# A change to a kernel

A Trainium2 kernel in Tile. Each change is traced through the code before it is run; then its result is given, and at the end why.

## The inputs

The reference program's inputs, by name, type and shape:

~~~text
x: float32 [32, 64, 512]
cond_2048: float32 [32, 512]
L0_cond_W_ih: float32 [512, 1536]
L0_cond_W_hh: float32 [512, 1536]
L0_cond_b_ih: float32 [1536]
L0_cond_b_hh: float32 [1536]
L0_attn_gamma: float32 [512]
L0_attn_Wq: float32 [512, 2048]
L0_attn_Wkv: float32 [512, 256]
L0_attn_Wo: float32 [2048, 512]
L0_cond2_coupling: float32 [512, 512]
L0_cond2_bias: float32 [512]
L0_ffn_w_gate: float32 [1408, 512]
L0_ffn_w_up: float32 [1408, 512]
L0_ffn_w_down: float32 [512, 1408]
L0_ffn_up_reorder_index: int32 [512]
L0_ffn_down_reorder_index: int32 [1408]
~~~

## The kernel

This version passes the check below. Parts that the changes do not touch are left out, as marked.

~~~python
import heapq
import itertools
from contextlib import ExitStack
import concourse.bass as bass
import concourse.tile as tile
from concourse import mybir
from concourse._compat import with_exitstack
F16 = mybir.dt.float16
F32 = mybir.dt.float32
BF16 = mybir.dt.bfloat16
I32 = mybir.dt.int32
AF = mybir.ActivationFunctionType
ALU = mybir.AluOpType
AX = mybir.AxisListType
PSUM = bass.MemoryType.PSUM
DRAM = bass.MemoryType.DRAM
P = 128
NB = 32
TB = 8
NT = NB * TB
D = 512
KC = D // P
H = 16
FF = 1408
FC = FF // P
WS = 256.0
IWS = 1.0 / WS
DT, EPS_F, ALPHA, BETA, CLAMP = 0.01, 0.08, 0.7, 0.8, 20.0
EXPO = 0x7F800000
FLOOR8 = 2.0**-6
ROUND8 = 1.5 * 2.0**20
class Plan:
    LAG = {"PE": 200.0, "V": 145.0, "S": 170.0, "G": 160.0, "SY": 0.0}
    OWN = {"PE": 0.0, "V": 130.0, "S": 145.0, "G": 105.0, "SY": 0.0}
    GROUP = 260.0
    TURNS = 8
    def __init__(self, tc):
        self.tc, self.ops, self.wr, self.rd, self.psum = tc, [], {}, {}, {}
        self.masks = {}
        self.group = None
    def region(self, ap):
        dims, size = ap.ap, ap.nbytes() // ap.size()
        key = (ap.tensor.name, ap.offset, dims, size)
        if key not in self.masks:
# ... lines 45 to 61 left out
    def touch(self, i, ap, wr, pre):
# ... lines 63 to 85 left out
        else:
            readers.setdefault(r, []).append(i)
    def add(self, eng, cost, call, out, ins, late=0.0, more=()):
        g = self.group
        if eng == "PE" and g and self.ops and self.ops[-1] is g and g["eng"] == "PE" and g["out"] == out.tensor.name \
# ... lines 91 to 104 left out
        op["pre"].discard(i)
    def place(self, pre, post, key):
        ops = self.ops
        wait = [len(p) for p in pre]
        ready, begin = [0.0] * len(ops), [0.0] * len(ops)
        soon = {e: [] for e in self.LAG}
# ... lines 111 to 116 left out
        for _ in ops:
# ... lines 118 to 131 left out
    def order(self):
# ... lines 133 to 135 left out
        for i in reversed(range(n)):
            o = ops[i]
            tail[i] += o["cost"]
            for j in o["pre"]:
                q = ops[j]
                lag = q["late"] + (self.OWN if q["eng"] == o["eng"] else self.LAG)[q["eng"]]
                pre[i].append((j, lag))
                post[j].append((i, lag))
                tail[j] = max(tail[j], tail[i] + lag)
        key, best = [-t for t in tail], None
        for _ in range(self.TURNS):
            end, begin, done = self.place(pre, post, key)
            if best is None or end < best[0]:
                best = end, begin, done
            key = [-(begin[i] + ops[i]["cost"]) for i in range(n)]
            back, begin, _ = self.place(post, pre, key)
            key = [-(begin[i] + ops[i]["cost"]) for i in range(n)]
        for o, t in zip(ops, best[1]):
            o["t"] = t
        return best[2]
    def run(self):
        with self.tc.manual_schedule():
            for i in self.order():
                for fn, a, kw in self.ops[i]["calls"]:
                    fn(*a, **kw)
class Space:
    def __init__(self, tile):
        self.base, self.pos, self.tags = tile, 0, {}
    def view(self, at, shape, dt):
        size = 2 if dt in (F16, BF16) else 4
        n = 1
        for d in shape[1:]:
            n *= d
        v = (self.base if dt == F32 else self.base.bitcast(dt))[:shape[0], at // size:at // size + n]
        names = "abcdef"[:len(shape) - 1]
        return v.rearrange(f"p ({' '.join(names)}) -> p {' '.join(names)}", **dict(zip(names, shape[1:]))), n * size
    def tile(self, shape, dt, name, tag=None, bufs=1):
        if tag is None or tag not in self.tags:
            at = []
            for _ in range(bufs):
                at.append(self.pos)
                self.pos += -(-self.view(0, shape, dt)[1] // 32) * 32
            assert self.pos <= 4 * self.base.shape[1], (name, self.pos)
            if tag is None:
                return self.view(at[0], shape, dt)[0]
            self.tags[tag] = [0, at, self.pos - at[-1]]
        t = self.tags[tag]
        t[0] += 1
        v, n = self.view(t[1][t[0] % len(t[1])], shape, dt)
        assert n <= t[2], name
        return v
class Engine:
    def __init__(self, plan, key, real):
        self.plan, self.key, self.real = plan, key, real
    def __getattr__(self, name):
        fn, key, plan = getattr(self.real, name), self.key, self.plan
        def call(out, *args, **kw):
            more = [kw["accum_out"]] if "accum_out" in kw else []
            ins = [getattr(a, "ap", a) if isinstance(a, bass.IndirectOffsetOnAxis) else a
                   for a in (*args, *(v for k, v in kw.items() if k != "accum_out"))]
            ins = [a for a in ins if isinstance(a, bass.AP)]
            n = out.size() // out.shape[0]
            late = 0.0
            if key == "PE":
                cost = max(25.0, 0.4375 * n)
                if ins[0].dtype == F32:
                    cost = max(213.0, 4 * cost)
                    cost = 4 * 0.4375 * max(n, 128)
            elif key == "V":
                n = max(n, ins[0].size() // ins[0].shape[0]) if ins else n
                sb = out.space != PSUM and all(a.space != PSUM for a in ins)
                cost = 68.0 + n * (6.5 if name == "reciprocal" else
                                   0.52 if sb and name in ("tensor_scalar", "tensor_copy", "memset") else 1.04)
                if any(a.size() == a.shape[0] for a in ins[1:]):
                    cost += 61.0
            elif key == "S":
                cost = (51.0 if ins[0].space == PSUM else 94.0) + 0.833 * n + (93.0 if len(ins) > 1 else 0.0)
            elif key == "G":
                if "dma" in name:
                    cost, late = 1040.0, 3000.0
                else:
                    cost = 148.0 + n * (2.1 if name == "tensor_tensor" else 0.94)
            else:
                cost, late = 560.0, 1600.0 + out.nbytes() / 150.0
            plan.add(key, cost, (fn, (out, *args), kw), out, ins, late, more)
        return call
@with_exitstack
def fused(ctx: ExitStack, tc: tile.TileContext, x, cond, wih, whh, bih, bhh, gamma,
# ... lines 224 to 226 left out
    V, S, G, PE, SY = (Engine(plan, k, e) for k, e in (
        ("V", nc.vector), ("S", nc.scalar), ("G", nc.gpsimd), ("PE", nc.tensor), ("SY", nc.sync)))
    NBLK = T // TB
    a_half = 0.5 * DT
    kS = a_half * IWS
    sb = ctx.enter_context(tc.tile_pool(name="sb", bufs=1))
    dram = ctx.enter_context(tc.tile_pool(name="dram", bufs=1, space=DRAM))
    psum = ctx.enter_context(tc.tile_pool(name="psum", bufs=1, space=PSUM))
    def block(name, size):
        return sb.tile([P, size // 4], F32, name=name)
    per = Space(block("per", 15 * 1024 + 128))
    keep = Space(block("keep", 28 * 1024))
    b_in, b_rec, b_att, b_mix = block("in", 32 * 1024 + 1024), block("rec", 33 * 1024 + 768), \
        block("att", 53 * 1024 + 256), block("mix", 45 * 1024 - 512)
    s_in, s_wo = Space(b_in), Space(b_in)
    s_rec, s_ffw = Space(b_rec), Space(b_rec)
    s_st, s_att = Space(b_att), Space(b_att)
    pa, pb = Space(b_mix), Space(b_mix)
    banks = [Space(psum.tile([P, 512], F32, name=f"bank{j}")) for j in range(8)]
    def psb_tile(j, shape=(P, 512), dt=F32):
        return banks[j].view(0, shape, dt)[0]
    nb, nbanks = [0], [2]
    def bank(shape=(P, 512), dt=F32):
        nb[0] += 1
        return psb_tile((6, 7, 5)[nb[0] % nbanks[0]], shape, dt)
    id32 = per.tile([P, P], F32, name="id32")
    id16 = per.tile([P, P], F16, name="id16")
    avg = per.tile([P, P], F32, name="avg")
    ones = per.tile([P, P], F32, name="ones")
    nhalf = per.tile([P, 2], F32, name="nhalf")
    cos_s = per.tile([P, T], F32, name="cos_s")
    sin_s = per.tile([P, T], F32, name="sin_s")
    mrow = per.tile([TB, P], BF16, name="mrow")
    mcol = per.tile([TB, 8, TB], BF16, name="mcol")
    gam = per.tile([P, KC], F32, name="gam")
    gam_s = per.tile([P, KC], F32, name="gam_s")
    def constants():
        SY.dma_start(id32, ident)
        S.copy(id16, id32)
        V.memset(avg, 1.0 / D)
        V.memset(ones, 1.0)
# ... lines 268 to 270 left out
        for dst, src, tag in ((mrow, rows, "mr"), (mcol.rearrange("p j t -> p (j t)"), mask, "mc")):
            st = s_st.tile([TB, P], F32, tag=tag, name=tag, bufs=1)
            sv = st[:, :src.shape[1]]
            SY.dma_start(sv, src)
            V.tensor_copy(dst, sv)
        SY.dma_start(gam, gamma)
        V.tensor_scalar(gam_s, gam, WS, None, ALU.mult)
    xn_d = [dram.tile([P, 2, KC, NT], F16, name=f"xn_d{n}") for n in range(NBLK)]
    x1_d = [dram.tile([P, KC, NT], F32, name=f"x1_d{n}") for n in range(NBLK)]
    v_d = [dram.tile([NT, 2, P], F16, name=f"v_d{n}") for n in range(NBLK)]
    wq_d = [dram.tile([P, KC, 2, P], F16, name=f"wq_d{h}") for h in range(H)]
    wgu_d = dram.tile([P, KC, 2, FF], F16, name="wgu_d")
    wdn_d = dram.tile([P, FC, D], F16, name="wdn_d")
    wo_d = [dram.tile([P, 2, D], F16, name=f"wo_d{h}") for h in range(H)]
    wsc = per.tile([P, 3, FC], F32, name="wsc")
    wsd = per.tile([P, KC], F32, name="wsd")
    umask = per.tile([P, KC], F32, name="umask")
    wkv_s = per.tile([P, KC, 2, 2 * P], F16, name="wkv_s")
    cpl = per.tile([P, KC, 2, D], F16, name="cpl")
    def split_w(dst, src, width, scale):
        for c0 in range(0, width, 1024):
            w = min(1024, width - c0)
            st = s_st.tile([P, 1024], F32, tag="wst", name="wst", bufs=6)
            SY.dma_start(st[:, :w], src[:, c0:c0 + w])
            hi, lo = dst[:, 0, c0:c0 + w], dst[:, 1, c0:c0 + w]
            S.activation(hi, st[:, :w], AF.Copy, scale=scale)
            V.scalar_tensor_tensor(lo, st[:, :w], scale, hi, ALU.mult, ALU.subtract)
    def quant(y, tmp, dst, e1, e2):
        V.tensor_scalar(tmp.bitcast(I32), y.bitcast(I32), EXPO, None, ALU.bitwise_and)
        V.tensor_scalar(tmp, tmp, FLOOR8, ROUND8, ALU.max, ALU.mult)
        e1.tensor_tensor(y, y, tmp, ALU.add)
        e2.tensor_tensor(dst, y, tmp, ALU.subtract)
    wih_s = s_in.tile([P, KC, 2, 3 * D], F16, name="wih_s")
    whh_s = s_rec.tile([P, KC, 2, 3 * D], F16, name="whh_s")
    brow = s_st.tile([1, 4, D], F32, name="brow")
    SY.dma_start(brow[:, 0:3, :], bih.rearrange("(o g d) -> o g d", o=1, g=3))
    SY.dma_start(brow[:, 3, :], bhh.rearrange("(o g d) -> o g d", o=1, g=3)[:, 2, :])
    brow2 = s_st.tile([1, 2, D], F32, name="brow2")
    SY.dma_start(brow2, bhh.rearrange("(o g d) -> o g d", o=1, g=3)[:, 0:2, :])
    V.tensor_tensor(brow[:, 0:2, :], brow[:, 0:2, :], brow2, ALU.add)
    bhl = pa.tile([2, 4, D], F16, name="bhl")
    blo = s_st.tile([1, 4, D], F16, name="blo")
# ... lines 313 to 315 left out
    one2 = s_rec.tile([2, P], F16, name="one2")
    V.memset(one2, 1.0)
    h0 = s_rec.tile([P, KC, NB], F32, name="h0")
    SY.dma_start(h0, cond.rearrange("(k p) b -> p k b", p=P))
    def load_x(n):
        xt = s_in.tile([P, KC, NT], F32, tag="xt", name="xt", bufs=1)
        SY.dma_start(xt, x[:, n * TB:(n + 1) * TB, :].rearrange("(k p) t b -> p k (t b)", p=P))
        xs = s_in.tile([P, KC, 2, NT], F16, tag="xs", name="xs", bufs=1)
        for k in range(KC):
            S.copy(xs[:, k, 0, :], xt[:, k, :])
            G.tensor_tensor(xs[:, k, 1, :], xt[:, k, :], xs[:, k, 0, :], ALU.subtract)
        return xs
    ST = 2 * NB
    def gates_in(q, xs):
        t0 = (q % 4) * ST
        pr = psb_tile(q % 2, (P, KC, 2, 2, NB))
        pz = psb_tile(2 + q % 2, (P, KC, 2, 2, NB))
        pn = psb_tile(5, (P, KC, ST))
        for g, out in ((0, lambda m: pr[:, m, :, 0, :]), (2, lambda m: pn[:, m, :]), (1, lambda m: pz[:, m, :, 0, :])):
            for m in range(KC):
                c = (g * KC + m) * P
                PE.matmul(out(m), bhl[:, g, m * P:(m + 1) * P], one2[:, :ST],
                          start=(m == 0), stop=False, skip_group_check=True)
                for k in range(KC):
                    for i, (wl, xl) in enumerate(((0, 0), (1, 0), (0, 1))):
                        PE.matmul(out(m), wih_s[:, k, wl, c:c + P], xs[:, k, xl, t0:t0 + ST],
                                  start=False, stop=(m == KC - 1 and k == KC - 1 and i == 2), skip_group_check=True)
        gn = s_rec.tile([P, KC, ST], F32, tag="gn", name="gn", bufs=2)
        S.copy(gn, pn)
        return pr, pz, gn
    def rec_mm(out, w, mbase, hh, part, start=False):
        for m in range(KC):
            c = (mbase + m) * P
            for k in range(KC):
                if part == 0:
                    PE.matmul(out(m)[:, 1, :], w[:, k, 1, c:c + P], hh[:, k, 0, :],
                              start=(start and m == 0 and k == 0), stop=False, skip_group_check=True)
                else:
                    PE.matmul(out(m), w[:, k, 0, c:c + P], hh[:, k, :, :],
                              start=False, stop=(m == KC - 1 and k == KC - 1), skip_group_check=True)
    def gru_step(gates, hprev, hh, hs, i):
        def t4(tag, bufs=1):
            return s_rec.tile([P, KC, NB], F32, tag=tag, name=tag, bufs=bufs)
# ... lines 359 to 361 left out
        def rr(m):
            return pr[:, m, j, :, :]
        def zz(m):
            return pz[:, m, j, :, :]
        def nn_(m):
            return pn[:, m, :, :]
# ... lines 368 to 376 left out
        tr = t4("g_tr")
        r = t4("g_r")
        V.tensor_reduce(r, pr[:, :, j, :, :].rearrange("p m h b -> p m b h"), AX.X, ALU.add)
        S.activation(tr, r, AF.Tanh, scale=0.5 * IWS)
# ... lines 381 to 385 left out
        S.activation(nn, hn, AF.Tanh, scale=IWS)
# ... lines 387 to 389 left out
        S.activation(tz, z, AF.Tanh, scale=0.5 * IWS)
# ... lines 391 to 394 left out
        hh2 = s_rec.tile([P, KC, 2, NB], F16, tag="hh", name="hh", bufs=2)
# ... lines 396 to 400 left out
    def norm(n, hs):
        h2 = hs.rearrange("p k t b -> p k (t b)")
        def t1(tag):
            return pa.tile([P, NT], F32, tag=tag, name=tag, bufs=1)
        s = t1("l_s")
        G.tensor_tensor(s, h2[:, 0, :], h2[:, 1, :], ALU.add)
        G.tensor_tensor(s, s, h2[:, 2, :], ALU.add)
        G.tensor_tensor(s, s, h2[:, 3, :], ALU.add)
        pm = bank((P, 2, NT))
        PE.matmul(pm[:, 0, :], avg, s, start=True, stop=True)
        xc = pa.tile([P, KC, NT], F32, tag="l_xc", name="l_xc", bufs=1)
        for k in range(KC):
            V.tensor_tensor(xc[:, k, :], h2[:, k, :], pm[:, 0, :], ALU.subtract)
        s = t1("l_s")
        S.activation(s, xc[:, 0, :], AF.Square)
        for k in range(1, KC):
            sq = t1("l_sq")
            S.activation(sq, xc[:, k, :], AF.Square)
            G.tensor_tensor(s, s, sq, ALU.add)
        pv = bank((P, 2))
        for j in range(2):
            PE.matmul(pv[:, j:j + 1], s[:, j * P:(j + 1) * P], avg[:, 0:1], start=True, stop=True)
        va = pa.tile([P, 2], F32, tag="l_v", name="l_v", bufs=1)
        V.tensor_scalar(va, pv, 1e-5, None, ALU.add)
        G.tensor_tensor(va, va, nhalf, ALU.pow)
        pb_ = bank((P, NT))
        for j in range(2):
            PE.matmul(pb_[:, j * P:(j + 1) * P], va[:, j:j + 1].broadcast_to([P, P]), id32, start=True, stop=True)
        xn = pa.tile([P, 2, KC, NT], F16, tag="xn", name="xn", bufs=1)
        for k in range(KC):
            V.tensor_tensor(xc[:, k, :], xc[:, k, :], pb_, ALU.mult)
            src = xc[:, k, :].rearrange("p (t b) -> p b t", b=NB)
            hi = xn[:, 0, k, :].rearrange("p (b t) -> p b t", b=NB)
            lo = xn[:, 1, k, :].rearrange("p (b t) -> p b t", b=NB)
            S.copy(hi, src)
            G.tensor_tensor(lo, src, hi, ALU.subtract)
        SY.dma_start(xn_d[n], xn)
    def ffn_prep(pp):
        d32 = didx.bitcast(I32)
        dix = pp.tile([P, FC, 2], I32, name="dix")
        G.dma_start(dix, d32.rearrange("(c p w) -> p c w", p=P, w=2))
        ddx = pp.tile([P, FC, 2], I32, name="ddx")
# ... lines 443 to 445 left out
        uix = pp.tile([P, KC, 2], I32, name="uix")
        G.dma_start(uix, uidx.bitcast(I32).rearrange("(c p w) -> p c w", p=P, w=2))
        uf = pp.tile([P, KC], F32, name="uf")
        V.tensor_copy(uf, uix[:, :, 0])
        io = pp.tile([P, D], F32, tag="tm", name="io", bufs=2)
        G.iota(io, [[1, D]], base=0, channel_multiplier=0, allow_small_or_imprecise_dtypes=True)
        oh = s_st.tile([P, KC, D], F16, tag="wst", name="oh")
        for c in range(KC):
            V.tensor_scalar(oh[:, c, :], io, uf[:, c:c + 1], None, ALU.is_equal)
        one16 = pp.tile([P, P], F16, name="one16")
# ... lines 456 to 459 left out
        cnt = pp.tile([P, D], F32, name="cnt")
        V.tensor_copy(cnt, pc)
        msk = pp.tile([P, D], F32, name="msk")
# ... lines 463 to 470 left out
        for c in range(FC):
            for s, w in enumerate((wg, wu)):
                wt = pp.tile([P, D], F32, tag="wt", name="wt", bufs=2)
                G.indirect_dma_start(wt, None, w, bass.IndirectOffsetOnAxis(ap=ddx[:, c, 0:1], axis=0))
                tm = pp.tile([P, D], F32, tag="tm", name="tm", bufs=2)
                G.tensor_tensor(tm, wt, msk, ALU.mult)
                am = pp.tile([P, 1], F32, tag="am", name="am", bufs=4)
                V.tensor_reduce(am, tm, AX.X, ALU.max, apply_absolute_value=True)
                V.tensor_scalar(wsc[:, s, c:c + 1], am, 1.0 / (448.0 * 448.0), None, ALU.mult)
                rc = pp.tile([P, 1], F32, tag="rc", name="rc", bufs=4)
# ... lines 481 to 484 left out
                q16 = pp.tile([P, D], F16, tag="q16", name="q16", bufs=1)
# ... lines 486 to 489 left out
                wr = pp.tile([P, KC, P], F16, tag="wr", name="wr", bufs=1)
# ... lines 491 to 493 left out
        def wd_tile(c):
            wd = pp.tile([P, D], F32, tag="wt", name="wd", bufs=2)
            G.indirect_dma_start(wd, None, wdt, bass.IndirectOffsetOnAxis(ap=dix[:, c, 0:1], axis=0))
            return wd
        mx = pp.tile([P, D], F32, tag="tm", name="mx", bufs=2)
        mn = pp.tile([P, D], F32, tag="tm", name="mn", bufs=2)
# ... lines 500 to 506 left out
        pt = bank((P, KC, P))
        for k in range(KC):
            PE.transpose(pt[:, k, :], mx[:, k * P:(k + 1) * P], id32)
        am = pp.tile([P, KC], F32, name="amd")
        V.tensor_reduce(am, pt, AX.X, ALU.max)
        V.tensor_scalar(wsd, am, 1.0 / (448.0 * 448.0), None, ALU.mult)
        rc = pp.tile([P, KC], F32, name="rcd")
        V.reciprocal(rc, am)
        V.tensor_scalar(rc, rc, 448.0, None, ALU.mult)
        dg = pp.tile([P, KC, P], F32, tag="wt", name="dgd", bufs=2)
# ... lines 517 to 523 left out
        for c in range(FC):
            y = wd_tile(c)
            G.tensor_tensor(y, y, rcb, ALU.mult)
            tm = pp.tile([P, D], F32, tag="tm", name="tm", bufs=2)
            q16 = pp.tile([P, D], F16, tag="q16", name="q16", bufs=1)
            quant(y, tm, q16, G, G)
            SY.dma_start(wdn_d[:, c, :], q16)
            yield
        V.tensor_tensor(wsc[:, 1, :], wsc[:, 1, :], wsc[:, 0, :], ALU.mult)
        V.tensor_scalar(wsc[:, 2, :], wsc[:, 0, :], 0.5, None, ALU.mult)
        V.tensor_scalar(wsc[:, 1, :], wsc[:, 1, :], 0.5, None, ALU.mult)
    kk = keep.tile([P, 2, NB, T], F16, name="kk")
    vv = keep.tile([P, NB, 2, P], F16, name="vv")
    at2 = [keep.tile([P, 8, 2, 64], F16, name=f"at{j}") for j in range(2)]
    for a in (kk, vv, *at2):
        G.memset(a, 0.0)
    qo = s_att.tile([P, NB, 2, P], F16, name="qo")
    wo_s = s_wo.tile([P, H, 2, D], F16, name="wo_s")
    def bc_t(tab, n, m):
        return tab[:, n * TB:(n + 1) * TB].unsqueeze(1).broadcast_to([P, m, TB])
    def mm3(ps, wT, xn):
        for k in range(KC):
            for q, (wl, xl) in enumerate(((0, 0), (0, 1), (1, 0))):
                PE.matmul(ps, wT(k, wl), xn[:, xl, k, :],
                          start=(k == 0 and q == 0), stop=(k == KC - 1 and q == 2))
    def rotate(n, ps, m, hi, lo):
        r = m * NB
        p3 = ps.rearrange("p (r t) -> p r t", t=TB)
        sw = s_att.tile([P, 2 * NB, TB], F32, tag="sw", name="sw", bufs=2)[:, 0:r]
        S.copy(sw[0:64], p3[64:128])
        S.copy(sw[64:128], p3[0:64])
        t1 = s_att.tile([P, 2 * NB, TB], F32, tag="t1", name="t1", bufs=2)[:, 0:r]
        V.tensor_tensor(t1, p3, bc_t(cos_s, n, r), ALU.mult)
        G.tensor_tensor(sw, sw, bc_t(sin_s, n, r), ALU.mult)
        G.tensor_tensor(t1, t1, sw, ALU.add)
        t4 = t1.rearrange("p (m b) t -> p m b t", m=m)
        S.copy(hi, t4)
        V.tensor_tensor(lo, t4, hi, ALU.subtract)
    def attn_head(n):
        j0, jn = n * TB, (n + 1) * TB
        xn = s_att.tile([P, 2, KC, NT], F16, tag="xnb", name="xnb", bufs=1)
        SY.dma_start(xn, xn_d[n])
        pk = bank((P, NT))
        mm3(pk, lambda k, l: wkv_s[:, k, l, 0:P], xn)
        rotate(n, pk, 1, *(kk[:, l:l + 1, :, j0:jn] for l in range(2)))
        for g in range(2):
            pv = bank((P, P))
            for k in range(KC):
                for q, (xl, wl) in enumerate(((0, 0), (0, 1), (1, 0))):
                    PE.matmul(pv, xn[:, xl, k, g * P:(g + 1) * P], wkv_s[:, k, wl, P:2 * P],
                              start=(k == 0 and q == 0), stop=(k == KC - 1 and q == 2))
            vt = s_att.tile([P, 2, P], F16, tag="vt", name="vt", bufs=2)
            S.activation(vt[:, 0, :], pv, AF.Copy, scale=IWS)
            V.scalar_tensor_tensor(vt[:, 1, :], pv, IWS, vt[:, 0, :], ALU.mult, ALU.subtract)
            SY.dma_start(v_d[n][g * P:(g + 1) * P], vt)
        for dup in (0, 64):
            SY.dma_start(vv[dup + j0:dup + jn], v_d[n].rearrange("(b t) l d -> t b l d", t=TB))
        yield
        for h2 in range(H // 2):
            ps = bank((P, 2, NT))
            for j in range(2):
                wqh = s_att.tile([P, KC, 2, P], F16, tag="wqh", name="wqh", bufs=4)
                SY.dma_start(wqh, wq_d[2 * h2 + j])
                mm3(ps[:, j, :], lambda k, l: wqh[:, k, l, :], xn)
            rotate(n, ps.rearrange("p m t -> p (m t)"), 2,
                   *(qo[:, :, l, 2 * h2 * TB:2 * (h2 + 1) * TB].rearrange("p b (m t) -> p m b t", m=2)
                     for l in range(2)))
            yield
        for g in range(4):
            at = at2[g % 2]
            ps = bank((P, 8, 64))
            PE.matmul(ps[:, :, j0:jn], mrow, mcol, start=True, stop=False, skip_group_check=True)
            for j in range(8):
                b = g * 8 + j
                for q, (ql, kl) in enumerate(((0, 0), (0, 1), (1, 0))):
                    PE.matmul(ps[:, j, 0:jn], qo[:, b, ql, :], kk[:, kl, b, 0:jn],
                              start=False, stop=(j == 7 and q == 2), skip_group_check=True)
            s = s_att.tile([P, 8, 64], F32, tag="sm", name="sm", bufs=2)
            sv = s[:, :, 0:jn]
            mx = s_att.tile([P, 8], F32, tag="mx", name="mx", bufs=2)
            V.tensor_reduce(mx, ps[:, :, 0:jn], AX.X, ALU.max)
            V.tensor_scalar(mx, mx, -P ** -0.5, None, ALU.mult)
            sm = s_att.tile([P, 8], F32, tag="ss", name="ss", bufs=2)
            for j in range(8):
                S.activation(sv[:, j], ps[:, j, 0:jn], AF.Exp, bias=mx[:, j:j + 1], scale=P ** -0.5,
                             accum_out=sm[:, j:j + 1])
            V.reciprocal(sm, sm)
            G.tensor_tensor(sv, sv, sm.unsqueeze(2).broadcast_to([P, 8, jn]), ALU.mult)
            S.copy(at[:, :, 0, 0:jn], sv)
            V.tensor_tensor(at[:, :, 1, 0:jn], sv, at[:, :, 0, 0:jn], ALU.subtract)
            pt = bank((P, 8, P), F16)
            for j in range(8):
                PE.transpose(pt[:, j, :], at[:, j, :, :].rearrange("p l c -> p (l c)"), id16)
            aT = s_att.tile([P, 8, P], F16, tag="aT", name="aT", bufs=2)
            S.copy(aT, pt)
            for j4 in range(2):
                po = bank((P, 4, P))
                for j in range(4):
                    b = g * 8 + j4 * 4 + j
                    for l in range(2):
                        PE.matmul(po[:, j, :], vv[:, b, l, :], aT[:, j4 * 4 + j, :], start=(l == 0), stop=(l == 1))
                b0 = g * 8 + j4 * 4
                S.copy(qo[:, b0:b0 + 4, 0, :], po)
                V.tensor_tensor(qo[:, b0:b0 + 4, 1, :], po, qo[:, b0:b0 + 4, 0, :], ALU.subtract)
            yield
    def attn_out(n):
        j0, jn = n * TB, (n + 1) * TB
        x1 = s_att.tile([P, KC, TB, NB], F32, tag="x1", name="x1", bufs=2)
        SY.dma_start(x1, x[:, j0:jn, :].rearrange("(k p) t b -> p k t b", p=P))
        for hf in range(2):
            po = psb_tile(1 + hf, (P, KC, 4, NB))
            t0 = 4 * hf
            for h in range(H):
                for m in range(KC):
                    for q, (wl, ol) in enumerate(((0, 0), (0, 1), (1, 0))):
                        PE.matmul(po[:, m], wo_s[:, h, wl, m * P:(m + 1) * P],
                                  qo[:, :, ol, h * TB + t0:h * TB + t0 + 4].rearrange("p b t -> p t b"), start=(h == 0 and m == 0 and q == 0),
                                  stop=(h == H - 1 and m == KC - 1 and q == 2), skip_group_check=True)
            xh = x1[:, :, t0:t0 + 4, :]
            V.scalar_tensor_tensor(xh, po, IWS, xh, ALU.mult, ALU.add)
            SY.dma_start(x1_d[n][:, :, t0 * NB:(t0 + 4) * NB], xh.rearrange("p m t b -> p m (t b)"))
            for m in range(KC):
                S.activation(xh[:, m], xh[:, m], AF.Identity, bias=bsc[:, m:m + 1], scale=a_half)
        return x1
    xs = load_x(0)
    for k in range(KC):
        split_w(wih_s[:, k], wih[k * P:(k + 1) * P, :], 3 * D, WS)
# ... lines 651 to 655 left out
    hh = s_rec.tile([P, KC, 2, NB], F16, tag="hh", name="hh", bufs=2)
    V.tensor_copy(hh[:, :, 0, :], h0)
    V.tensor_tensor(hh[:, :, 1, :], h0, hh[:, :, 0, :], ALU.subtract)
    for k in range(KC):
        split_w(wkv_s[:, k], wkv[k * P:(k + 1) * P, :], 2 * P, gam_s[:, k:k + 1])
        split_w(cpl[:, k], coup[k * P:(k + 1) * P, :], D, WS)
    bsc = per.tile([P, KC], F32, name="bsc")
    SY.dma_start(bsc, fbias)
    V.tensor_scalar(bsc, bsc, -ALPHA / BETA, a_half, ALU.add, ALU.mult)
    first = attn_head(0)
    def wq_prep():
        for k in range(KC):
            for g in range(H // 4):
                st = s_st.tile([P, 4, P], F32, tag="wst", name="wst")
                SY.dma_start(st, wq[k * P:(k + 1) * P, g * 512:(g + 1) * 512].rearrange("p (h c) -> p h c", h=4))
                sp = s_st.tile([P, 4, 2, P], F16, tag="wsp", name="wsp", bufs=2)
                S.activation(sp[:, :, 0, :], st, AF.Copy, scale=gam_s[:, k:k + 1])
                V.scalar_tensor_tensor(sp[:, :, 1, :], st, gam_s[:, k:k + 1], sp[:, :, 0, :], ALU.mult, ALU.subtract)
                for h in range(4):
                    SY.dma_start(wq_d[4 * g + h][:, k], sp[:, h])
            yield
    def wo_prep():
        for h in range(H):
            st = pa.tile([P, D], F32, tag="wt", name="st")
            SY.dma_start(st, wo[h * P:(h + 1) * P, :])
            sp = pa.tile([P, 2, D], F16, tag="tm", name="sp")
            S.activation(sp[:, 0, :], st, AF.Copy, scale=WS)
            V.scalar_tensor_tensor(sp[:, 1, :], st, WS, sp[:, 0, :], ALU.mult, ALU.subtract)
            SY.dma_start(wo_d[h], sp)
            if h % 2:
                yield
    bulk = itertools.chain(wq_prep(), ffn_prep(pa), wo_prep())
    for n in range(NBLK):
        hs = pa.tile([P, KC, TB, NB], F32, tag="hs", name="hs", bufs=2)
        for i in range(TB):
            hprev, hh = gru_step(gates[i // 2 % 2], hprev, hh, hs, i)
            if i % 2 == 1:
                q = 4 * n + i // 2 + 2
                if q % 4 == 0 and q // 4 < NBLK:
                    xs = load_x(q // 4)
                if q // 4 < NBLK:
                    gates[q % 2] = gates_in(q, xs)
            if n > 0 and i % 2 == 0:
                next(first, None)
        norm(n, hs)
        for _ in range(4 if n < NBLK - 1 else 100):
            next(bulk, None)
    nbanks[0] = 3
    for _ in first:
        pass
    for h in range(0, H):
        SY.dma_start(wo_s[:, h], wo_d[h])
    wgu = s_ffw.tile([P, KC, 2, FF], F16, name="wgu")
    wdn = s_ffw.tile([P, FC, D], F16, name="wdn")
    q1 = pb.tile([P, KC, NB], F32, name="q0")
    SY.dma_start(q1, cond.rearrange("(k p) b -> p k b", p=P))
    pi = pb.tile([P, KC, NB], F32, tag="f_pi", name="pi0", bufs=2)
    V.tensor_scalar(pi, q1, -ALPHA / BETA, a_half, ALU.add, ALU.mult)
    PLO, PHI = a_half * (-CLAMP - ALPHA / BETA), a_half * (CLAMP - ALPHA / BETA)
    A_, c_ = a_half * a_half * EPS_F, a_half * EPS_F * BETA
# ... lines 716 to 723 left out
    def fhn_step(q1, pi, drv, dst):
        def t4(tag, bufs=1):
            return pb.tile([P, KC, NB], F32, tag=tag, name=tag, bufs=bufs)
        def stt(out, a, k, b, op1=ALU.add):
            V.scalar_tensor_tensor(out, a, k, b, ALU.mult, op1)
        def couple(q):
            tt = pb.tile([P, KC, 2, NB], F16, tag="f_tt", name="f_tt", bufs=2)
            S.activation(tt[:, :, 0, :], q, AF.Tanh)
            th = t4("f_th")
            S.activation(th, q, AF.Tanh)
            V.tensor_tensor(tt[:, :, 1, :], th, tt[:, :, 0, :], ALU.subtract)
            nev[0] += 1
            ps = psb_tile(0, (P, KC, 2, NB))
            rec_mm(lambda m: ps[:, m, :, :], cpl, 0, tt, 0, start=True)
            rec_mm(lambda m: ps[:, m, :, :], cpl, 0, tt, 1)
            return ps
        def local(q, f):
            s, v = t4("f_s"), t4("f_v")
            S.activation(s, q, AF.Square, scale=(f / 3.0) ** 0.5)
            V.scalar_tensor_tensor(v, s, -f, q, ALU.add, ALU.mult)
            return v
        def finish(ps, base, k, tag):
            q = t4(tag)
            stt(q, ps[:, :, 1, :], k, base)
            stt(q, ps[:, :, 0, :], k, q)
            return q
        w, r1, r2, r3, m, f, g = (t4(x) for x in ("f_w", "f_r1", "f_r2", "f_r3", "f_m", "f_f", "f_g"))
        u1, u2 = t4("f_u"), t4("f_u2")
        ps = couple(q1)
# ... lines 753 to 757 left out
        S.activation(u1, pi, AF.Copy, scale=c_)
# ... lines 759 to 765 left out
        S.activation(u2, pi, AF.Copy, scale=g0_)
        stt(g, q1, g1_, u2)
        q2 = finish(ps, b, kS, "f_q2")
        ps = couple(q2)
        v = local(q2, a_half)
        b = t4("f_b")
        G.tensor_tensor(b, r2, v, ALU.subtract)
        stt(r3, q2, -2.0 * A_, r3)
        stt(f, q2, 1.0 + 2.0 * c_ * A_, f)
        stt(g, q2, g2_, g)
        q3 = finish(ps, b, kS, "f_q3")
        ps = couple(q3)
        v = local(q3, 2.0 * a_half)
        b = t4("f_b")
        G.tensor_tensor(b, r3, v, ALU.subtract)
        stt(f, q3, 2.0 - 2.0 * A_, f)
        stt(g, q3, g3_, g)
        q4 = finish(ps, b, 2.0 * kS, "f_q4")
        ps = couple(q4)
        v = local(q4, a_half / 3.0)
        b = t4("f_b")
        G.tensor_tensor(f, f, q4, ALU.add)
        stt(b, f, 1.0 / 3.0, v, ALU.subtract)
        qn = finish(ps, b, kS / 3.0, "f_q2")
        V.tensor_scalar(dst, qn, CLAMP, -CLAMP, ALU.min, ALU.max)
        pn = t4("f_pi", 2)
        stt(g, q4, g4_, g)
        V.tensor_scalar(pn, g, PHI, PLO, ALU.min, ALU.max)
        return dst, pn
    FT = 4 * NB
    def row_max(src, tag):
        m1 = pb.tile([P, FT], F32, tag="m1", name="m1", bufs=1)
        V.tensor_reduce(m1, src.rearrange("p c t -> p t c"), AX.X, ALU.max, apply_absolute_value=True)
        pt = fbank((P, P))
        PE.transpose(pt, m1, id32)
        am = pb.tile([P, 2], F32, tag="am", name="am", bufs=2)
        V.tensor_reduce(am[:, 0:1], pt, AX.X, ALU.max)
        V.reciprocal(am[:, 1:2], am[:, 0:1])
        V.tensor_scalar(am[:, 1:2], am[:, 1:2], 448.0, None, ALU.mult)
        pb_ = fbank((P, 2, FT))
        for j in range(2):
            PE.matmul(pb_[:, j, :], am[:, j:j + 1].broadcast_to([P, P]), id32, start=True, stop=True)
        ab = pb.tile([P, 2, FT], F32, tag=f"ab{tag}", name="ab", bufs=1)
        S.copy(ab, pb_)
        return ab[:, 0, :], ab[:, 1, :]
    nf = [0]
    def fbank(shape):
        nf[0] += 1
        return psb_tile(3 + nf[0] % 2, shape)
    def ffn_tile(i, qt):
        n, o = i // 2, (i % 2) * FT
        key = n + 1 + 0.5 * (i % 2)
        x1 = pb.tile([P, KC, FT], F32, tag="x1c", name="x1c", bufs=1)
        SY.dma_start(x1, x1_d[n][:, :, o:o + FT])
        qm = pb.tile([P, KC, FT], F32, tag="tmq", name="qm", bufs=1)
        for k in range(KC):
            S.activation(qm[:, k, :], qt[:, k, :], AF.Copy, scale=umask[:, k:k + 1])
        ab, rc = row_max(qm, "x")
        qx = pb.tile([P, KC, FT], F16, tag="qx", name="qx", bufs=1)
        y = pb.tile([P, KC, FT], F32, tag="qy", name="qy", bufs=1)
        G.tensor_tensor(y, qt, rc.unsqueeze(1).broadcast_to([P, KC, FT]), ALU.mult)
        tm = pb.tile([P, KC, FT], F32, tag="tmq", name="tmq", bufs=1)
        quant(y, tm, qx, V, G)
        tt = pb.tile([P, FC, FT], F32, tag="tt", name="tt", bufs=1)
        for c0 in range(0, FC, 2):
            nc_ = min(2, FC - c0)
            ps = fbank((P, 2, 2, FT))
            for c in range(c0, c0 + nc_):
                for s in range(2):
                    for k in range(KC):
                        PE.matmul(ps[:, c - c0, s, :], wgu[:, k, s, c * P:(c + 1) * P], qx[:, k, :],
                                  start=(k == 0), stop=(k == KC - 1))
            g = pb.tile([P, 2, FT], F32, tag="g", name="g", bufs=2)
            V.tensor_tensor(g[:, 0:nc_], ps[:, 0:nc_, 0, :], ab.unsqueeze(1).broadcast_to([P, nc_, FT]), ALU.mult)
            th = pb.tile([P, 2, FT], F32, tag="th", name="th", bufs=1)
            for c in range(c0, c0 + nc_):
                S.activation(th[:, c - c0], g[:, c - c0], AF.Tanh, scale=wsc[:, 2, c:c + 1])
            V.scalar_tensor_tensor(g[:, 0:nc_], th[:, 0:nc_], 1.0, g[:, 0:nc_], ALU.add, ALU.mult)
            u = pb.tile([P, 2, FT], F32, tag="u", name="u", bufs=2)
            for c in range(c0, c0 + nc_):
                S.activation(u[:, c - c0], ps[:, c - c0, 1, :], AF.Copy, scale=wsc[:, 1, c:c + 1])
            G.tensor_tensor(tt[:, c0:c0 + nc_], u[:, 0:nc_], g[:, 0:nc_], ALU.mult)
        at_, rc = row_max(tt, "t")
        G.tensor_tensor(at_, at_, ab, ALU.mult)
        tq = pb.tile([P, FC, FT], F16, tag="tq", name="tq", bufs=1)
        for c0 in range(0, FC, 4):
            c1 = min(FC, c0 + 4)
            y = tt[:, c0:c1, :]
            V.tensor_tensor(y, y, rc.unsqueeze(1).broadcast_to([P, c1 - c0, FT]), ALU.mult)
            tm = pb.tile([P, KC, FT], F32, tag="tmq", name="tmq", bufs=1)
            quant(y, tm[:, 0:c1 - c0, :], tq[:, c0:c1, :], V, G)
        ps = fbank((P, KC, FT))
        for m in range(KC):
            for c in range(FC):
                PE.matmul(ps[:, m, :], wdn[:, c, m * P:(m + 1) * P], tq[:, c, :], start=(c == 0), stop=(c == FC - 1))
            y = pb.tile([P, FT], F32, tag="yo", name="yo", bufs=2)
            V.scalar_tensor_tensor(y, ps[:, m, :], wsd[:, m:m + 1], at_, ALU.mult, ALU.mult)
            G.tensor_tensor(x1[:, m, :], y, x1[:, m, :], ALU.add)
        SY.dma_start(out[:, i * FT:(i + 1) * FT].rearrange("(k p) t -> p k t", p=P), x1)
    dr = attn_out(0)
    SY.dma_start(wgu, wgu_d)
    SY.dma_start(wdn, wdn_d)
    done = []
    for n in range(NBLK):
        cur, trc = dr, []
        for i in range(TB):
            if i % 4 == 0:
                trc.append(pb.tile([P, KC, 4, NB], F32, tag="trc", name="trc", bufs=4))
            q1, pi = fhn_step(q1, pi, cur[:, :, i, :], trc[-1][:, :, i % 4, :])
        if n + 1 < NBLK:
            for _ in attn_head(n + 1):
                pass
            dr = attn_out(n + 1)
        for j, tr in enumerate(done):
            ffn_tile(2 * (n - 1) + j, tr.rearrange("p k t b -> p k (t b)"))
        done = trc
    for j, tr in enumerate(done):
        ffn_tile(2 * (NBLK - 1) + j, tr.rearrange("p k t b -> p k (t b)"))
    plan.run()
_NAMES = ["x", "cond_2048", "L0_cond_W_ih", "L0_cond_W_hh", "L0_cond_b_ih", "L0_cond_b_hh", "L0_attn_gamma",
          "L0_attn_Wq", "L0_attn_Wkv", "L0_attn_Wo", "L0_cond2_coupling", "L0_cond2_bias", "L0_ffn_w_gate",
          "L0_ffn_w_up", "L0_ffn_w_down", "L0_ffn_up_reorder_index", "L0_ffn_down_reorder_index"]
def layouts(inputs, T=64):
# ... lines 889 to 901 left out
    ang = (np.arange(T, dtype=f)[None, :] * freq[:, None]).astype(f)
    a["cos"] = (np.concatenate([np.cos(ang), np.cos(ang)]) * f(IWS)).astype(f)
    a["sin"] = (np.concatenate([-np.sin(ang), np.sin(ang)]) * f(IWS)).astype(f)
    row, col = np.arange(TB)[:, None], np.arange(64)[None, :] % TB
    a["rows"] = (np.arange(P)[None, :] % TB == row).astype(f)
    a["mask"] = np.where(col > row, f(-3e38), f(0)).astype(f)
    a["ident"] = np.eye(P, dtype=f)
    return a
def program(arrays, T=64):
    import concourse.bacc as bacc
    nc = bacc.Bacc("TRN2", target_bir_lowering=False, num_devices=1)
    named, args = {}, []
    for name, v in arrays.items():
        named[f"in_{name}_dram"] = v
        args.append(nc.dram_tensor(f"in_{name}_dram", v.shape, mybir.dt.from_np(v.dtype), kind="ExternalInput").ap())
    args.append(nc.dram_tensor("out_0_dram", (D, T * NB), F32, kind="ExternalOutput").ap())
    with tile.TileContext(nc, schedule_with_timeline_sim=True) as tc:
        fused(tc, *args, T=T)
    return nc, named
def kernel(**inputs):
    import numpy as np
    from concourse.bass_utils import run_bass_kernel_spmd
    nc, named = program(layouts(inputs))
    r = run_bass_kernel_spmd(nc, [named], core_ids=[0])
    got = r.results[0]["out_0_dram"]
    return np.ascontiguousarray(got.reshape(D, 64, NB).transpose(2, 1, 0))
~~~

## The check

Each version is built for the chip and then run in the instruction-level simulator with its race detector on. The run must end, and the outputs must be finite and agree with the reference within bounds. A version can fail by a data race, a semaphore race, a deadlock, NaN or inf, wrong values, a read of memory that it has not written, or a refusal by the build. The simulator fills memory that was never written with NaN and refuses most reads of bytes that still belong to an earlier tile. Tile gives a tile its slot at its first write; tiles of one tag take their slots in the order in which the code first writes them, while other ready work may be reordered; a deadlock over slots is found when the kernel is built. The race detector takes semaphore waits and drains, with what follows from them, as order. Queue order serves between TensorE's matmuls and transposes, except in the row-tile case below; on another engine it does not order a compute instruction's write after an earlier compute instruction's read, whatever the distance. It also counts as data races, when nothing orders them, two engines on one PSUM bank and 32-partition quadrant, reads included; two matmuls from different row tiles of one tiling mode into one bank and quadrant; and two Pool instructions in which different Q7 cores both read or both write the same 16 partitions, the cores being counted from each operand's start partition. A wait on an engine's compute instruction covers its earlier compute instructions. Most reads of SBUF or PSUM bytes last written under another tensor's name are refused, padding included.

## Change 1, to the kernel above

~~~diff
--- before.py
+++ after.py
@@ -169,6 +169,8 @@
         v = (self.base if dt == F32 else self.base.bitcast(dt))[:shape[0], at // size:at // size + n]
         names = "abcdef"[:len(shape) - 1]
         return v.rearrange(f"p ({' '.join(names)}) -> p {' '.join(names)}", **dict(zip(names, shape[1:]))), n * size
+    def over(self, tag, shape, dt):
+        return self.view(self.tags[tag][1][0], shape, dt)[0]
     def tile(self, shape, dt, name, tag=None, bufs=1):
         if tag is None or tag not in self.tags:
             at = []
@@ -234,10 +236,10 @@
     psum = ctx.enter_context(tc.tile_pool(name="psum", bufs=1, space=PSUM))
     def block(name, size):
         return sb.tile([P, size // 4], F32, name=name)
-    per = Space(block("per", 15 * 1024 + 128))
+    per = Space(block("per", 15 * 1024))
     keep = Space(block("keep", 28 * 1024))
-    b_in, b_rec, b_att, b_mix = block("in", 32 * 1024 + 1024), block("rec", 33 * 1024 + 768), \
-        block("att", 53 * 1024 + 256), block("mix", 45 * 1024 - 512)
+    b_in, b_rec, b_att, b_mix = block("in", 32 * 1024), block("rec", 33 * 1024), \
+        block("att", 58 * 1024 + 256), block("mix", 41 * 1024 + 512)
     s_in, s_wo = Space(b_in), Space(b_in)
     s_rec, s_ffw = Space(b_rec), Space(b_rec)
     s_st, s_att = Space(b_att), Space(b_att)
@@ -245,10 +247,11 @@
     banks = [Space(psum.tile([P, 512], F32, name=f"bank{j}")) for j in range(8)]
     def psb_tile(j, shape=(P, 512), dt=F32):
         return banks[j].view(0, shape, dt)[0]
-    nb, nbanks = [0], [2]
     def bank(shape=(P, 512), dt=F32):
-        nb[0] += 1
-        return psb_tile((6, 7, 5)[nb[0] % nbanks[0]], shape, dt)
+        return psb_tile(6, shape, dt)
+    ring, turn = [7], itertools.count()
+    def abank(shape, dt=F32):
+        return psb_tile(ring[next(turn) % len(ring)], shape, dt)
     id32 = per.tile([P, P], F32, name="id32")
     id16 = per.tile([P, P], F16, name="id16")
     avg = per.tile([P, P], F32, name="avg")
@@ -559,15 +562,17 @@
         t4 = t1.rearrange("p (m b) t -> p m b t", m=m)
         S.copy(hi, t4)
         V.tensor_tensor(lo, t4, hi, ALU.subtract)
-    def attn_head(n):
+    drive = []
+    FT = 4 * NB
+    def attention(n):
         j0, jn = n * TB, (n + 1) * TB
         xn = s_att.tile([P, 2, KC, NT], F16, tag="xnb", name="xnb", bufs=1)
         SY.dma_start(xn, xn_d[n])
-        pk = bank((P, NT))
+        pk = abank((P, NT))
         mm3(pk, lambda k, l: wkv_s[:, k, l, 0:P], xn)
         rotate(n, pk, 1, *(kk[:, l:l + 1, :, j0:jn] for l in range(2)))
         for g in range(2):
-            pv = bank((P, P))
+            pv = abank((P, P))
             for k in range(KC):
                 for q, (xl, wl) in enumerate(((0, 0), (0, 1), (1, 0))):
                     PE.matmul(pv, xn[:, xl, k, g * P:(g + 1) * P], wkv_s[:, k, wl, P:2 * P],
@@ -580,18 +585,19 @@
             SY.dma_start(vv[dup + j0:dup + jn], v_d[n].rearrange("(b t) l d -> t b l d", t=TB))
         yield
         for h2 in range(H // 2):
-            ps = bank((P, 2, NT))
+            ps = abank((P, 2, NT))
             for j in range(2):
-                wqh = s_att.tile([P, KC, 2, P], F16, tag="wqh", name="wqh", bufs=4)
+                wqh = s_att.tile([P, KC, 2, P], F16, tag="wqh", name="wqh", bufs=3)
                 SY.dma_start(wqh, wq_d[2 * h2 + j])
                 mm3(ps[:, j, :], lambda k, l: wqh[:, k, l, :], xn)
             rotate(n, ps.rearrange("p m t -> p (m t)"), 2,
                    *(qo[:, :, l, 2 * h2 * TB:2 * (h2 + 1) * TB].rearrange("p b (m t) -> p m b t", m=2)
                      for l in range(2)))
             yield
-        for g in range(4):
+        def values(g):
             at = at2[g % 2]
-            ps = bank((P, 8, 64))
+            ao = s_att.tile([P, 8, 2, P], F16, tag="ao", name="ao", bufs=2)
+            ps = abank((P, 8, 64))
             PE.matmul(ps[:, :, j0:jn], mrow, mcol, start=True, stop=False, skip_group_check=True)
             for j in range(8):
                 b = g * 8 + j
@@ -611,40 +617,48 @@
             G.tensor_tensor(sv, sv, sm.unsqueeze(2).broadcast_to([P, 8, jn]), ALU.mult)
             S.copy(at[:, :, 0, 0:jn], sv)
             V.tensor_tensor(at[:, :, 1, 0:jn], sv, at[:, :, 0, 0:jn], ALU.subtract)
-            pt = bank((P, 8, P), F16)
+            pt = abank((P, 8, P), F16)
             for j in range(8):
                 PE.transpose(pt[:, j, :], at[:, j, :, :].rearrange("p l c -> p (l c)"), id16)
-            aT = s_att.tile([P, 8, P], F16, tag="aT", name="aT", bufs=2)
-            S.copy(aT, pt)
             for j4 in range(2):
-                po = bank((P, 4, P))
+                aT = s_att.tile([P, 4, P], F16, tag="aT", name="aT", bufs=3)
+                S.copy(aT, pt[:, j4 * 4:j4 * 4 + 4, :])
+                po = abank((P, 4, P))
                 for j in range(4):
                     b = g * 8 + j4 * 4 + j
                     for l in range(2):
-                        PE.matmul(po[:, j, :], vv[:, b, l, :], aT[:, j4 * 4 + j, :], start=(l == 0), stop=(l == 1))
-                b0 = g * 8 + j4 * 4
-                S.copy(qo[:, b0:b0 + 4, 0, :], po)
-                V.tensor_tensor(qo[:, b0:b0 + 4, 1, :], po, qo[:, b0:b0 + 4, 0, :], ALU.subtract)
-            yield
-    def attn_out(n):
-        j0, jn = n * TB, (n + 1) * TB
-        x1 = s_att.tile([P, KC, TB, NB], F32, tag="x1", name="x1", bufs=2)
-        SY.dma_start(x1, x[:, j0:jn, :].rearrange("(k p) t b -> p k t b", p=P))
-        for hf in range(2):
-            po = psb_tile(1 + hf, (P, KC, 4, NB))
-            t0 = 4 * hf
+                        PE.matmul(po[:, j, :], vv[:, b, l, :], aT[:, j, :], start=(l == 0), stop=(l == 1))
+                b0 = j4 * 4
+                S.copy(ao[:, b0:b0 + 4, 0, :], po)
+                V.tensor_tensor(ao[:, b0:b0 + 4, 1, :], po, ao[:, b0:b0 + 4, 0, :], ALU.subtract)
+            return ao
+        def project(g, ao):
+            po = psb_tile(1 + g % 2, (P, KC, TB, 8))
             for h in range(H):
                 for m in range(KC):
                     for q, (wl, ol) in enumerate(((0, 0), (0, 1), (1, 0))):
                         PE.matmul(po[:, m], wo_s[:, h, wl, m * P:(m + 1) * P],
-                                  qo[:, :, ol, h * TB + t0:h * TB + t0 + 4].rearrange("p b t -> p t b"), start=(h == 0 and m == 0 and q == 0),
+                                  ao[:, :, ol, h * TB:(h + 1) * TB].rearrange("p b t -> p t b"),
+                                  start=(h == 0 and m == 0 and q == 0),
                                   stop=(h == H - 1 and m == KC - 1 and q == 2), skip_group_check=True)
-            xh = x1[:, :, t0:t0 + 4, :]
-            V.scalar_tensor_tensor(xh, po, IWS, xh, ALU.mult, ALU.add)
-            SY.dma_start(x1_d[n][:, :, t0 * NB:(t0 + 4) * NB], xh.rearrange("p m t b -> p m (t b)"))
+            xg = x1.rearrange("p k t b -> p (k t) b")[:, :, g * 8:(g + 1) * 8]
+            V.scalar_tensor_tensor(xg, po.rearrange("p k t b -> p (k t) b"), IWS, xg, ALU.mult, ALU.add)
+        aos = [values(0)]
+        yield
+        aos.append(values(1))
+        yield
+        x1 = s_att.tile([P, KC, TB, NB], F32, tag="x1", name="x1", bufs=2)
+        SY.dma_start(x1, x[:, j0:jn, :].rearrange("(k p) t b -> p k t b", p=P))
+        for g in range(4):
+            project(g, aos[g])
+            if g < 2:
+                aos.append(values(g + 2))
+        for hf in range(2):
+            xh = x1[:, :, 4 * hf:4 * hf + 4, :].rearrange("p m t b -> p m (t b)")
+            SY.dma_start(x1_d[n][:, :, hf * FT:(hf + 1) * FT], xh)
             for m in range(KC):
                 S.activation(xh[:, m], xh[:, m], AF.Identity, bias=bsc[:, m:m + 1], scale=a_half)
-        return x1
+        drive.append(x1)
     xs = load_x(0)
     for k in range(KC):
         split_w(wih_s[:, k], wih[k * P:(k + 1) * P, :], 3 * D, WS)
@@ -662,7 +676,7 @@
     bsc = per.tile([P, KC], F32, name="bsc")
     SY.dma_start(bsc, fbias)
     V.tensor_scalar(bsc, bsc, -ALPHA / BETA, a_half, ALU.add, ALU.mult)
-    first = attn_head(0)
+    first = attention(0)
     def wq_prep():
         for k in range(KC):
             for g in range(H // 4):
@@ -685,6 +699,7 @@
             if h % 2:
                 yield
     bulk = itertools.chain(wq_prep(), ffn_prep(pa), wo_prep())
+    npre = 0
     for n in range(NBLK):
         hs = pa.tile([P, KC, TB, NB], F32, tag="hs", name="hs", bufs=2)
         for i in range(TB):
@@ -695,16 +710,17 @@
                     xs = load_x(q // 4)
                 if q // 4 < NBLK:
                     gates[q % 2] = gates_in(q, xs)
-            if n > 0 and i % 2 == 0:
+            if n > 0 and i % 2 == 0 and npre < 11:
+                npre += 1
                 next(first, None)
         norm(n, hs)
-        for _ in range(4 if n < NBLK - 1 else 100):
+        for _ in range(5 if n < NBLK - 1 else 100):
             next(bulk, None)
-    nbanks[0] = 3
+    ring += [6, 5]
+    for h in range(0, H):
+        SY.dma_start(wo_s[:, h], wo_d[h])
     for _ in first:
         pass
-    for h in range(0, H):
-        SY.dma_start(wo_s[:, h], wo_d[h])
     wgu = s_ffw.tile([P, KC, 2, FF], F16, name="wgu")
     wdn = s_ffw.tile([P, FC, D], F16, name="wdn")
     q1 = pb.tile([P, KC, NB], F32, name="q0")
@@ -792,7 +808,6 @@
         stt(g, q4, g4_, g)
         V.tensor_scalar(pn, g, PHI, PLO, ALU.min, ALU.max)
         return dst, pn
-    FT = 4 * NB
     def row_max(src, tag):
         m1 = pb.tile([P, FT], F32, tag="m1", name="m1", bufs=1)
         V.tensor_reduce(m1, src.rearrange("p c t -> p t c"), AX.X, ALU.max, apply_absolute_value=True)
@@ -805,7 +820,7 @@
         pb_ = fbank((P, 2, FT))
         for j in range(2):
             PE.matmul(pb_[:, j, :], am[:, j:j + 1].broadcast_to([P, P]), id32, start=True, stop=True)
-        ab = pb.tile([P, 2, FT], F32, tag=f"ab{tag}", name="ab", bufs=1)
+        ab = pb.tile([P, 2, FT], F32, tag=f"ab{tag}", name="ab", bufs=2 if tag == "x" else 1)
         S.copy(ab, pb_)
         return ab[:, 0, :], ab[:, 1, :]
     nf = [0]
@@ -814,18 +829,16 @@
         return psb_tile(3 + nf[0] % 2, shape)
     def ffn_tile(i, qt):
         n, o = i // 2, (i % 2) * FT
-        key = n + 1 + 0.5 * (i % 2)
-        x1 = pb.tile([P, KC, FT], F32, tag="x1c", name="x1c", bufs=1)
-        SY.dma_start(x1, x1_d[n][:, :, o:o + FT])
-        qm = pb.tile([P, KC, FT], F32, tag="tmq", name="qm", bufs=1)
+        qm = pb.tile([P, KC, FT], F32, tag="tmx", name="qm", bufs=1)
         for k in range(KC):
             S.activation(qm[:, k, :], qt[:, k, :], AF.Copy, scale=umask[:, k:k + 1])
         ab, rc = row_max(qm, "x")
         qx = pb.tile([P, KC, FT], F16, tag="qx", name="qx", bufs=1)
         y = pb.tile([P, KC, FT], F32, tag="qy", name="qy", bufs=1)
         G.tensor_tensor(y, qt, rc.unsqueeze(1).broadcast_to([P, KC, FT]), ALU.mult)
-        tm = pb.tile([P, KC, FT], F32, tag="tmq", name="tmq", bufs=1)
+        tm = pb.tile([P, KC, FT], F32, tag="tmx", name="tmx", bufs=1)
         quant(y, tm, qx, V, G)
+        yield
         tt = pb.tile([P, FC, FT], F32, tag="tt", name="tt", bufs=1)
         for c0 in range(0, FC, 2):
             nc_ = min(2, FC - c0)
@@ -845,6 +858,7 @@
             for c in range(c0, c0 + nc_):
                 S.activation(u[:, c - c0], ps[:, c - c0, 1, :], AF.Copy, scale=wsc[:, 1, c:c + 1])
             G.tensor_tensor(tt[:, c0:c0 + nc_], u[:, 0:nc_], g[:, 0:nc_], ALU.mult)
+        yield
         at_, rc = row_max(tt, "t")
         G.tensor_tensor(at_, at_, ab, ALU.mult)
         tq = pb.tile([P, FC, FT], F16, tag="tq", name="tq", bufs=1)
@@ -852,8 +866,10 @@
             c1 = min(FC, c0 + 4)
             y = tt[:, c0:c1, :]
             V.tensor_tensor(y, y, rc.unsqueeze(1).broadcast_to([P, c1 - c0, FT]), ALU.mult)
-            tm = pb.tile([P, KC, FT], F32, tag="tmq", name="tmq", bufs=1)
+            tm = pb.over("u", [P, KC, FT], F32)
             quant(y, tm[:, 0:c1 - c0, :], tq[:, c0:c1, :], V, G)
+        x1 = pb.over("g", [P, KC, FT], F32)
+        SY.dma_start(x1, x1_d[n][:, :, o:o + FT])
         ps = fbank((P, KC, FT))
         for m in range(KC):
             for c in range(FC):
@@ -862,25 +878,35 @@
             V.scalar_tensor_tensor(y, ps[:, m, :], wsd[:, m:m + 1], at_, ALU.mult, ALU.mult)
             G.tensor_tensor(x1[:, m, :], y, x1[:, m, :], ALU.add)
         SY.dma_start(out[:, i * FT:(i + 1) * FT].rearrange("(k p) t -> p k t", p=P), x1)
-    dr = attn_out(0)
+    behind = []
+    def feed(i, tr):
+        tile_ = ffn_tile(i, tr.rearrange("p k t b -> p k (t b)"))
+        next(tile_)
+        for old in behind:
+            for _ in old:
+                pass
+        next(tile_)
+        behind[:] = [tile_]
     SY.dma_start(wgu, wgu_d)
     SY.dma_start(wdn, wdn_d)
     done = []
     for n in range(NBLK):
-        cur, trc = dr, []
+        cur, trc = drive[n], []
         for i in range(TB):
             if i % 4 == 0:
                 trc.append(pb.tile([P, KC, 4, NB], F32, tag="trc", name="trc", bufs=4))
             q1, pi = fhn_step(q1, pi, cur[:, :, i, :], trc[-1][:, :, i % 4, :])
         if n + 1 < NBLK:
-            for _ in attn_head(n + 1):
+            for _ in attention(n + 1):
                 pass
-            dr = attn_out(n + 1)
         for j, tr in enumerate(done):
-            ffn_tile(2 * (n - 1) + j, tr.rearrange("p k t b -> p k (t b)"))
+            feed(2 * (n - 1) + j, tr)
         done = trc
     for j, tr in enumerate(done):
-        ffn_tile(2 * (NBLK - 1) + j, tr.rearrange("p k t b -> p k (t b)"))
+        feed(2 * (NBLK - 1) + j, tr)
+    for tile_ in behind:
+        for _ in tile_:
+            pass
     plan.run()
 _NAMES = ["x", "cond_2048", "L0_cond_W_ih", "L0_cond_W_hh", "L0_cond_b_ih", "L0_cond_b_hh", "L0_attn_gamma",
           "L0_attn_Wq", "L0_attn_Wkv", "L0_attn_Wo", "L0_cond2_coupling", "L0_cond2_bias", "L0_ffn_w_gate",
~~~

### Trace

**Step 1. Hunks in order.**
- `Space.over` gives a view at slot 0 of a tag.
- Block sizes change: per, in, rec and mix shrink, att grows.
- `bank` is now always PSUM bank 6. `abank` rotates over `ring`, which starts as `[7]`.
- `attn_head` and `attn_out` merge into the generator `attention`: wqh gets 3 buffers, ao is new (2 slots), aT is halved (3 slots), and projection runs per group g on banks 1 and 2.
- The prologue takes at most 11 steps of `first`, 5 steps of `bulk` per block, then `ring += [6, 5]`. The wo_s loads move ahead of the rest of `first`.
- `abx` gets 2 slots, `tmq` becomes `tmx`, and x1c is replaced by `over("g")` and tm by `over("u")`.
- `ffn_tile` becomes a three-part generator driven by `feed`.

**Step 2. Space.**
- SBUF blocks: 15 + 28 + 32 + 33 + 58.25 + 41.5 = 207.75 KiB, or 212736 bytes. The Trainium skill's SBUF page puts the usable amount at about 208 KiB, 212992 bytes.
- in: wih_s 24576 + xt 4096 + xs 4096 = 32768, exact. wo_s is 16·2·512·2 = 32768, exact.
- ffw: 22528 + 11264 = 33792, exactly 33 KiB. The gru tags are partly left out, so their total cannot be formed.
- att: qo 16384, sw 4096, t1 4096, xnb 4096, vt 1024, wqh 6144, ao 8192, sm 4096, mx and ss 128, aT 3072, x1 8192. This sums to 59520, against 59648.
- per: the visible tiles sum to 15328, against 15360.
- pb: the fhn tiles come to 10752, trc 8192, and the ffn tiles 23360. This sums to 42304, against 42496.
- pa: ffn_prep is partly left out, so its total stays open. No printed line overflows.

**Step 3. `over`.** Does tm over "u" destroy live data? u has two adjacent slots of 1024 bytes, and tm needs 4·128·4 = 2048. Within one tile, u and g are last read in part two by `G.tensor_tensor(tt[:, c0:c0 + nc_], ...)`. tm and x1 are used in part three. `feed` runs part one of the new tile, then part three of the old, then part two of the new, so no part two falls inside an old part three. `x1` is loaded by `SY.dma_start(x1, x1_d[n]...)` before its first read. The lines of `feed` close this.

**Step 4. `abx` with two slots.** Tile i+1 writes its ab in part one, before tile i reads its own in `G.tensor_tensor(at_, at_, ab, ALU.mult)`. The two use different slots. qx of tile i was read in its part two, already earlier in program order. tt of tile i+1 is written only after the old part three.

**Step 5. The bulk pace.** Five steps in block 0 run the four yields of wq_prep and then enter ffn_prep, which writes `oh` over the att block. `first` starts only at n = 1, so its xnb and qo do not exist yet. Moving `oh` earlier removes an overlap in time rather than adding one.

**Step 6. How far does `first` run while `ring` is `[7]`?** The yields of `attention` are one after K and V, eight after the query heads (H // 2 = 8), one after `aos = [values(0)]`, and one after `aos.append(values(1))`. The guard `npre < 11` lets eleven steps through. With `n > 0 and i % 2 == 0` there are four per block:
- n = 1 gives steps 1 to 4.
- n = 2 gives steps 5 to 8.
- n = 3 gives steps 9 to 11.

Step 10 runs `values(0)` and step 11 runs `values(1)`. `ring += [6, 5]` stands after the whole loop, so both run with one bank. Each call gives `ring[next(turn) % 1]` = 7.

**Step 7. `values(0)` on one bank.**
- `ps = abank((P, 8, 64))` is bank 7. It is read by the reduce and the Exp activations, so it is finished before pt.
- `pt = abank((P, 8, P), F16)` is bank 7 again: 8·128·2 = 2048 bytes, the full bank. The transposes fill it.
- j4 = 0: `S.copy(aT, pt[:, j4 * 4:j4 * 4 + 4, :])` takes bytes 0 to 1023. Then `po = abank((P, 4, P))` is bank 7, and 4·128·4 = 2048 bytes are again the full bank. The matmuls for j = 0 to 3, with `start=(l == 0)`, overwrite all of it.
- j4 = 1: the copy takes `pt[:, 4:8, :]`, bytes 1024 to 2047. These now hold po[:, 2] and po[:, 3], which are fp32 attention outputs, not the transposed weights.

The removed code had `S.copy(aT, pt)` over all eight before any po, so pt was dead by then. Could the planner rescue the order? The copy is issued after the matmuls in program order and needs their bytes, so a correct dependency keeps the copy behind the overwrite. No reordering restores pt.

**Step 8. With three banks.** In the later calls ps, pt and the two po take four consecutive turns. po for j4 = 0 differs from pt, and po for j4 = 1 returns to the bank of ps, already read. Only `values(0)` and `values(1)` of block 0 are hit.

**Step 9. What kind of failure?** The bytes were written under the same bank tensor, so no unwritten-memory or foreign-name refusal follows. The accesses carry true dependencies, so this is not a race. The copy reads fp32 words as fp16 pairs. The high half of a value of ordinary size has a moderate fp16 exponent. The low half is mantissa bits 15 to 0, whose bits 14 to 10 become the fp16 exponent. vv is a hi plus lo pair of fp16 values weighted by softmax, so these bits are well filled. About one low half in 32 has all ones there, which is inf or NaN. The copy takes 512 halves on each of 128 partitions, half of them low halves, so about a thousand such values are expected.

These enter `PE.matmul(po[:, j, :], vv[:, b, l, :], aT[:, j, :], ...)`, which sums over the partitions, so one bad element spoils its whole column. ao, project, x1 and `x1_d` carry it on, and the residual read in ffn_tile brings it to out. A clamp in fhn_step does not cover that path.

**Step 10. Remaining places.**
- ao: slots 1, 0, then `values(2)` reuses slot 1 after `project(0, ...)` has read it.
- Banks 1 and 2 are used by project after the gates are finished.
- wo_s is loaded before the first project, after the 100 bulk steps filled wo_d.
- `drive.append(x1)` precedes `drive[n]` in each block.

**Step 11. Weighing.** The clobbered pt is certain on every schedule and comes in block 0. Plain finite wrong values would need every low half to miss the all-ones exponent, which is very unlikely. The forecast is inf or NaN on the way to the output, with finite wrong values second.

Verdict before the run: it produces NaN or inf (chance of passing: 3 in 100).

### Result

The version produced NaN or inf.

~~~text
NonfiniteError: bank7_76 has 1028 nan elements, 1.568603515625%
~~~

## Trying a fix

Step 7 found this fault: the message's bank7_76 is the one bank of `ring`, and its 1028 nan elements, 1.568603515625% of 128 by 512, come from the second aT half. Both halves must be copied before the first po takes the bank.

~~~diff
--- before.py
+++ after.py
@@ -621,7 +621,11 @@
             for j in range(8):
                 PE.transpose(pt[:, j, :], at[:, j, :, :].rearrange("p l c -> p (l c)"), id16)
+            halves = []
             for j4 in range(2):
                 aT = s_att.tile([P, 4, P], F16, tag="aT", name="aT", bufs=3)
                 S.copy(aT, pt[:, j4 * 4:j4 * 4 + 4, :])
+                halves.append(aT)
+            for j4 in range(2):
+                aT = halves[j4]
                 po = abank((P, 4, P))
                 for j in range(4):
~~~

Both copies now precede the first po, so bank 7 holds nothing live when the matmuls overwrite it. Two aT halves are live at once and three slots exist, so the 59520 bytes of the att block stay as they were. The second po follows both reads of the first. A fault in the new projection or in the split `ffn_tile` could have been hidden behind the NaN, but the printed lines show none. Chance of passing: 88 in 100.

The patched version passed the check.

The run confirms that reading both halves before the first `po` removes the NaN and that no second fault stood behind it in the check; the patched version was not run on a chip. This is a cure. The 1028 elements do not come from the second `aT` half, as the text before the run puts it: they are fp16 values among the 128 by 512 in bank 7 that the copy into that half reads. NaN carried from `aT` into `po` would fill whole columns of 128 elements, and 1028 is no multiple of 128. Another place would be `npre < 11`: with 9, both `values` calls would wait for three banks (not run). No run tested the other hunks alone.

## Why change 1 failed

The deciding rule comes from the code: a full tile of 2048 bytes owns its bank until its last piece is read, and `abank` hands that bank out again. Before the change a single `S.copy(aT, pt)` emptied `pt` ahead of any `po`. A chip would be harmed (not run), since the program itself replaces the transposed weights.

The trace in hindsight. Steps 6, 7 and 8 decided it, and they hold. Recounted, the yields are 1 + 8 + 1 + 1 = 11, and the att, per and pb sums of 59520, 15328 and 42304 bytes hold. Step 9's "about a thousand such values" is 32768/32 = 1024 against 1028 reported; that the low bits are well filled was a guess, which the count supports. The fault was reported at the bank, before the path to the output mattered. Step 2 left the gru and pa totals open because of left-out lines; the patched version passed with the same blocks, so neither total overflows.

To carry over. When a change splits one evacuation of a PSUM tile into pieces inside a loop that also takes new banks, run the bank rotation at its smallest ring size and check that every piece is read before the bank is handed out again.
